# A change to a kernel

A Trainium2 kernel in raw Bass. Each change is traced through the code before it is run; then its result is given, and at the end why.

## The inputs

From the reference program:

~~~python
kernel_name = 'mk_adaln_d1_jaxref_r4_1a3681'
~~~

The reference program's inputs, by name, type and shape:

~~~text
L0_attn_x: float32 [1, 4096, 256]
L0_attn_Wq: float32 [16, 16, 16]
L0_attn_Wp: float32 [256, 256]
L0_attn_bp: float32 [256]
L0_ffn_ln_gamma: float32 [256]
L0_ffn_ln_beta: float32 [256]
L0_ffn_fc1_q: int32 [256, 1024]
L0_ffn_fc1_scales: float32 [2, 1024]
L0_ffn_fc1_bias: float32 [1024]
L0_ffn_fc2_q: int32 [1024, 256]
L0_ffn_fc2_scales: float32 [8, 256]
L0_ffn_fc2_bias: float32 [256]
L0_c: float32 [1, 256]
L0_wmod: float32 [256, 1536]
~~~

## The kernel

This version passes the check below. Parts that the changes do not touch are left out, as marked.

~~~python
from contextlib import ExitStack
import concourse.bass as bass
from concourse import mybir
F32, F16, I32 = mybir.dt.float32, mybir.dt.float16, mybir.dt.int32
ALU = mybir.AluOpType
ACT = mybir.ActivationFunctionType
AX = mybir.AxisListType
P = 128
BANK = 512
N, D = 4096, 256
H, E = 16, 16
F = 1024
EPS = 1e-5
TILES = N // P
HALF = N // 2
DC = D // P
FT = F // P
GT = BANK // P
G = N // BANK
E1 = E + 1
KEEP = E - 2
KAPPA_BITS = 13
REACH = 120.0
Q_HEADS = 4
Q_GROUPS = H // Q_HEADS
GROUPS = G * Q_GROUPS
STEPS = TILES // 2
PAIRS = STEPS * Q_HEADS
S_RING, P_RING, K_RING = 3, 12, 4
K_STEPS = STEPS // 4
K_PAIRS = K_STEPS * Q_HEADS
FILL_K, FILL_Q = 16 * 8, 16 * 10
RSQRT_STEPS = 12
SIZES = [3] * 20 + [2] * 2
ENDS = [sum(SIZES[:r + 1]) for r in range(len(SIZES))]
STARTS = [0] + ENDS[:-1]
UNITS = [0, 0] + [2 - r % 2 for r in range(2, len(SIZES))]
WEIGHED = [sum(UNITS[:r + 1]) for r in range(len(SIZES))]
PLACE_ROUND = range(1, len(SIZES), 2)
SLOTS = len(PLACE_ROUND)
TURN_ATT, PROJECT, TURN_Z2, UP, DOWN = 0, 2, 9, 11, 28
class Scope:
    def __init__(self, ctx, nc, stage):
        self.nc, self.stage, self.stack = nc, stage, ctx.enter_context(ExitStack())
    def take(self, name, words):
        return self.stack.enter_context(self.nc.sbuf_tensor(f"{self.stage}_{name}", [P, words], F32))[:, :]
    def banks(self, name, n):
        return self.stack.enter_context(self.nc.psum_tensor(f"{self.stage}_{name}", [P, n, BANK], F32))[:, :, :]
    def close(self):
        self.stack.close()
def wait(eng, semaphore, value):
    if value > 0:
        eng.wait_ge(semaphore, value)
def rsqrt(dve, y, v, work, step, n):
    shifted, square = work[:, 0, :], work[:, 1, :]
    v_eps = work[:, 2, :]
    k = n * RSQRT_STEPS
    dve.tensor_scalar(v_eps, v, EPS, None, ALU.add).then_inc(step, 1)
    dve.wait_ge(step, k + 1)
    dve.tensor_scalar(shifted.bitcast(I32), v_eps.bitcast(I32), 1, None, ALU.logical_shift_right).then_inc(step, 1)
    dve.wait_ge(step, k + 2)
    dve.tensor_scalar(y.bitcast(I32), shifted.bitcast(I32), -1.0, float(0x5F3759DF), ALU.mult, ALU.add).then_inc(step, 1)
    for i in range(3):
        dve.wait_ge(step, k + (3 + 3 * i))
        dve.tensor_tensor(square, y, y, ALU.mult).then_inc(step, 1)
        dve.wait_ge(step, k + (4 + 3 * i))
        dve.scalar_tensor_tensor(out=square, in0=square, scalar=-0.5, in1=v_eps, op0=ALU.mult, op1=ALU.mult).then_inc(step, 1)
        dve.wait_ge(step, k + (5 + 3 * i))
        dve.scalar_tensor_tensor(out=y, in0=square, scalar=1.5, in1=y, op0=ALU.add, op1=ALU.mult).then_inc(step, 1)
    dve.wait_ge(step, k + RSQRT_STEPS)
def adaln_layer(nc, x, wq_t, wp_t, bp, gamma, beta, fc1_q, fc1_s, fc1_b, fc2_q, fc2_s, fc2_b,
                c_in, wmod, eye, out):
    ctx = ExitStack()
    def sb(name, shape, dt=F32):
        return ctx.enter_context(nc.sbuf_tensor(name, shape, dt))
    def sem(name):
        return ctx.enter_context(nc.semaphore(name))
    with ctx:
        parts_dram = nc.dram_tensor("parts_dram", [2, D, N], F16, kind="Internal").ap()
        shift_dram = nc.dram_tensor("shift_dram", [2, H, N], F16, kind="Internal").ap()
        ident = sb("ident", [P, P])
# ... lines 82 to 84 left out
        w1 = sb("w1", [P, DC, F])
        w2 = sb("w2", [P, FT, D])
        wp = sb("wp", [P, DC, D])
        mod = sb("mod", [P, 6, D])
        mod_col = sb("mod_col", [P, 4])
        bp_ga = sb("bp_ga", [P, D])
        b2_gb = sb("b2_gb", [P, D])
        gamma_col = sb("gamma_col", [P, DC])
        beta_col = sb("beta_col", [P, DC])
        b1_col = sb("b1_col", [P, FT])
        norms = sb("norms", [P, TILES, H])
        shifts = sb("shifts", [P, TILES, H])
        hidden = sb("hidden", [P, FT, BANK])
        z1 = sb("z1", [P, GT, D])
# ... lines 99 to 143 left out
        with nc.Block() as block:
            @block.sync
            def _(sp):
                sp.dma_start(silu_c[:, 0, :], c_in).then_inc(c_loaded, 16)
                sp.dma_start(x_in[:, 0:GT, :], x_v[:, 0:GT, :]).then_inc(x_loaded[0], 16)
                sp.dma_start(wmod_sb, wmod.rearrange("(k p) m -> p k m", p=P)).then_inc(wmod_in, 16)
                sp.dma_start(ident[:, :], eye).then_inc(const_in, 16)
                sp.wait_ge(diag_zero, 1)
                for h in range(H):
                    k, r = divmod(h, H // DC)
                    sp.dma_start(wq_diag[E * r:E * r + E, k, E * r:E * r + E], wq_t[h]).then_inc(wq_in, 16)
                for g in range(1, G):
                    sp.dma_start(x_in[:, GT * g:GT * g + GT, :], x_v[:, GT * g:GT * g + GT, :]).then_inc(x_loaded[g], 16)
                for g in range(G):
                    sp.wait_ge(part_lo, g + 1)
                    for k in range(DC):
                        sp.dma_start(parts_dram[:, k * P:(k + 1) * P, g * BANK:(g + 1) * BANK].rearrange("s p n -> p s n"),
                                     q_parts[:, g % 2, :, k * BANK:(k + 1) * BANK]).then_inc(parts_stored[g % 2], 16)
                for r in range(2):
                    sp.wait_ge(parts_stored[r], 16 * DC * (G // 2))
            @block.gpsimd
            def _(pool):
                pool.memset(wq_diag, 0.0).then_inc(diag_zero, 1)
                pool.memset(ones, 1.0).then_inc(c_step, 1)
                pool.memset(values[:, :, :, E:E1], 1.0).then_inc(ones_set, 1)
                pool.wait_ge(ones_set, 1)
                for b in range(2):
                    pool.memset(keys[64 * b + 32:64 * b + 64, :, :, :], -float(1 << KAPPA_BITS)).then_inc(kappa_set, 1)
                    pool.wait_ge(kappa_set, b + 1)
            @block.scalar
            def _(act):
                act.wait_ge(c_loaded, 16)
                act.activation(silu_c[:, 1, :], silu_c[:, 0, :], ACT.Exp, scale=-1.0).then_inc(c_exp, 1)
                for i in range(3):
                    act.wait_ge(mod_mm, i + 1)
                    act.activation(mod[:, 2 * i:2 * i + 2, :], ps_mod.rearrange("p (s d) -> p s d", s=2), ACT.Copy).then_inc(mod_copied, 1)
                act.wait_ge(col_ready, 2)
                for g in range(G):
                    act.wait_ge(z_turned, g + 1)
                    wait(act, q_tok_mm, g)
                    for k in range(DC):
                        last = act.activation(h_feat[:, k, :], ps_turn[:, k, :], ACT.Identity,
                                              bias=mod_col[:, k:k + 1], scale=mod_col[:, 2 + k:3 + k])
                    last.then_inc(h_ready, 1)
                    if g == 0:
                        act.wait_ge(gains_ready, 1)
                    act.wait_ge(q_feat_mm, g + 1)
                    wait(act, parts_stored[g % 2], (g // 2) * (16 * DC))
                    act.activation(q_parts[:, g % 2, 0, :], ps_qf.rearrange("p k n -> p (k n)"), ACT.Copy, scale=double_gain)\
                       .then_inc(part_hi, 1)
                    act.wait_ge(q_tok_mm, g + 1)
                    act.activation(values[:, g * GT:(g + 1) * GT, :, 0:E],
                                   ps_qt.rearrange("p b (t h e) -> p (b t) h e", h=H, e=E), ACT.Copy).then_inc(v_copied, 1)
                    wait(act, norms_ready, g)
                    act.activation(q_sq, ps_qt.rearrange("p b n -> p (b n)"), ACT.Square).then_inc(sq_ready, 1)
            @block.tensor
            def _(pe):
                pe.wait_ge(wide_ready, 1)
                pe.wait_ge(wmod_in, 16)
                for j in range(4):
                    for k in range(DC):
                        last = pe.matmul(ps_col[:, j:j + 1], wmod_sb[:, k, j * P:(j + 1) * P], silu_c[:, 3, k:k + 1],
                                         start=(k == 0), stop=(k == DC - 1))
                last.then_inc(col_mm, 1)
                for i in range(3):
                    wait(pe, mod_copied, i)
                    for k in range(DC):
                        last = pe.matmul(ps_mod, silu_wide[:, k, :], wmod_sb[:, k, i * BANK:(i + 1) * BANK],
                                         start=(k == 0), stop=(k == DC - 1))
                    last.then_inc(mod_mm, 1)
                pe.wait_ge(const_in, 16)
                pe.wait_ge(wq_in, 16 * H)
                for g in range(G):
                    pe.wait_ge(z_ready, g + 1)
                    wait(pe, h_ready, g)
                    for k in range(DC):
                        for t in range(GT):
                            last = pe.transpose(ps_turn[:, k, t * P:(t + 1) * P], z_tok[:, g % 2, t, k * P:(k + 1) * P], ident[:, :])
                    last.then_inc(z_turned, 1)
                    if g == 0:
                        pe.wait_ge(bound_step, 4)
                        pe.wait_ge(mod_copied, 3)
                        for k in range(DC):
                            last = pe.matmul(ps_mod[:, k * P:(k + 1) * P], bound_wide[:, k, :], wq_abs[:, k, :],
                                             start=True, stop=True)
                        last.then_inc(bound_mm, 1)
                    pe.wait_ge(h_ready, g + 1)
                    wait(pe, part_lo, g)
                    for k in range(DC):
                        last = pe.matmul(ps_qf[:, k, :], wq_diag[:, k, :], h_feat[:, k, :], start=True, stop=True)
                    last.then_inc(q_feat_mm, 1)
                    wait(pe, sq_ready, g)
                    for t in range(GT):
                        for k in range(DC):
                            col = (t % 2) * D + k * P
                            last = pe.matmul(ps_qt[:, t // 2, col:col + P], h_feat[:, k, t * P:(t + 1) * P], wq_diag[:, k, :],
                                             start=True, stop=True)
                    last.then_inc(q_tok_mm, 1)
            @block.vector
            def _(dve):
# ... lines 244 to 252 left out
                def rstd_of(first, last, n):
                    dve.wait_ge(moments_done, last)
                    rsqrt(dve, rstd[:, first * GT:last * GT], moments[:, first * GT:last * GT, 1],
                          rsqrt_work[:, :, 0:(last - first) * GT], rstd_done, n)
                def normalise(g):
                    wait(dve, z_turned, g - 1)
                    for t in range(GT):
                        tile = g * GT + t
# ... lines 261 to 263 left out
                def split(g):
                    dve.wait_ge(part_hi, g + 1)
                    dve.scalar_tensor_tensor(out=q_parts[:, g % 2, 1, :], in0=ps_qf.rearrange("p k n -> p (k n)"), scalar=double_gain,
                                             in1=q_parts[:, g % 2, 0, :], op0=ALU.mult, op1=ALU.subtract).then_inc(part_lo, 1)
                def square_sums(g):
                    dve.wait_ge(sq_ready, g + 1)
                    dve.tensor_reduce(norms[:, g * GT:(g + 1) * GT, :], q_sq.rearrange("p (t h e) -> p t h e", t=GT, h=H),
                                      AX.X, ALU.add).then_inc(norms_ready, 1)
                dve.wait_ge(c_exp, 1)
                dve.tensor_scalar(silu_c[:, 2, :], silu_c[:, 1, :], 1.0, None, ALU.add).then_inc(c_step, 1)
                dve.wait_ge(c_step, 2)
                dve.reciprocal(silu_c[:, 1, :], silu_c[:, 2, :]).then_inc(c_step, 1)
# ... lines 276 to 285 left out
                dve.tensor_copy(mod_col[:, 0:2], ps_col[:, 0:2]).then_inc(col_ready, 1)
                dve.tensor_scalar(mod_col[:, 2:4], ps_col[:, 2:4], 1.0, None, ALU.add).then_inc(col_ready, 1)
                dve.wait_ge(wq_in, 16 * H)
                dve.scalar_tensor_tensor(out=wq_abs, in0=wq_diag, scalar=-1.0, in1=wq_diag, op0=ALU.mult, op1=ALU.max).then_inc(bound_step, 1)
# ... lines 290 to 294 left out
                dve.scalar_tensor_tensor(out=bound[:, 1, :], in0=bound[:, 0, :], scalar=16.0, in1=bound[:, 1, :],
                                         op0=ALU.mult, op1=ALU.add).then_inc(bound_step, 1)
                dve.wait_ge(bound_step, 3)
                for k in range(DC):
# ... lines 299 to 309 left out
                dve.tensor_scalar(gain_bits[:, 1:2], gain_bits[:, 4:5], 2.0, -147.0, ALU.mult, ALU.add)
                dve.tensor_scalar(gain_bits[:, 2:3], gain_bits[:, 4:5], -2.0, 401.0 - KAPPA_BITS, ALU.mult, ALU.add).then_inc(gain_step, 1)
                dve.wait_ge(gain_step, 4)
                dve.tensor_scalar(gains[:, 0:3].bitcast(I32), gain_bits[:, 0:3], 23, None, ALU.logical_shift_left).then_inc(gains_ready, 1)
# ... lines 314 to 374 left out
        FILL_MAX = 16 * 6
        def load_fall(eng, head, slot):
            rows = bass.ds(head * E, E)
            def put(stack, first, parts, src):
                dst = stack[first * E:(first + parts) * E, bass.ds(slot, 1), :].rearrange("s a n -> s (a n)")
                eng.dma_start(dst, src).then_inc(max_stacks, 16)
            def part(s, times):
                return parts_dram[s:s + 1, rows, :].broadcast_to([times, E, N])
# ... lines 383 to 390 left out
        with nc.Block() as block:
            @block.sync
            def _(sp):
                load_keys(sp, 0)
                load_asks(sp, 0, 0)
                load_keys(sp, 1)
                sp.wait_ge(fits_ready, 1)
                with sp.If(sp.value_load(fits[0:1, 0:1], min_val=0, max_val=1) == 0):
                    load_fall(sp, 0, 0)
                    sp.wait_ge(max_stacks, FILL_MAX)
                    load_fall(sp, 1, 1)
                    with sp.Fori(2, H) as h:
                        sp.wait_ge(row_scores, (h - 1) * (2 * TILES) + 1)
                        load_fall(sp, h, h % 2)
                    sp.wait_ge(max_stacks, FILL_MAX * H)
                sp.wait_ge(split_step, 2)
                for part in range(2):
                    sp.dma_start(shift_dram[part].rearrange("(o h) (t n) -> (h t) o n", o=4, n=P),
                                 shift_parts[:, part, :].rearrange("p (o n) -> p o n", o=4)).then_inc(shift_stored, 16)
                sp.wait_ge(shift_stored, 32)
            @block.tensor
            def _(pe):
                pe.wait_ge(top_step, 2)
                pe.transpose(turned[0:H, 0:P], top_wide, ident[:, :]).then_inc(top_turned, 1)
                pe.wait_ge(top_step, 4)
                pe.matmul(ps_half[0][:, 1, 0:H], ones16[0:H, :], top_diag[0:H, :], start=True, stop=True).then_inc(top_bc, 1)
                pe.wait_ge(fits_ready, 1)
                with pe.If(pe.value_load(fits[0:1, 0:1], min_val=0, max_val=1) == 0):
                    with pe.Fori(0, H) as h:
                        with pe.Fori(0, TILES) as t:
                            pe.wait_ge(max_stacks, (h + 1) * FILL_MAX)
                            for half in range(2):
                                pe.wait_ge(half_free[half], h * TILES + (t + 1))
                                for j in range(4 * half, 4 * half + 4):
                                    last = pe.matmul(ps_half[half][:, j % 4, :],
                                                     fall_k[0:64, bass.ds(h % 2, 1), bass.ds(t * P, P)].rearrange("p a n -> p (a n)"),
                                                     fall_q[0:64, bass.ds(h % 2, 1), j * BANK:(j + 1) * BANK].rearrange("p a n -> p (a n)"),
                                                     start=True, stop=True)
                                last.then_inc(row_scores, 1)
                pe.wait_ge(shift_set, 1)
                for o in range(4):
                    last = pe.transpose(turned[:, o * P:(o + 1) * P], shift_now[:, o * P:(o + 1) * P], ident[:, :])
                last.then_inc(shift_turned, 1)
            @block.gpsimd
            def _(pool):
                pool.memset(ones16, 1.0).then_inc(top_step, 1)
                pool.wait_ge(top_step, 1)
            @block.scalar
            def _(act):
                act.wait_ge(guess_step, 1)
                act.activation(shifts[:, :, :], shifts[:, :, :], ACT.Sqrt, scale=4.0).then_inc(root_done, 1)
            @block.vector
            def _(dve):
                dve.wait_ge(top_step, 1)
                dve.tensor_reduce(top_wide, norms[:, :, :].rearrange("p t h -> p h t"), AX.X, ALU.max).then_inc(top_step, 1)
                dve.wait_ge(top_turned, 1)
                dve.tensor_reduce(top_by_head[0:H, :], turned[0:H, 0:P], AX.X, ALU.max).then_inc(top_step, 1)
                dve.wait_ge(top_step, 3)
                dve.tensor_scalar(top_diag[0:H, :], ident[0:H, 0:H], top_by_head[0:H, 0:1], None, ALU.mult).then_inc(top_step, 1)
                dve.wait_ge(top_bc, 1)
                dve.tensor_copy(top_wide, ps_half[0][:, 1, 0:H]).then_inc(top_step, 1)
                dve.wait_ge(top_step, 5)
                dve.tensor_tensor(shifts[:, :, :], norms[:, :, :], top_wide.unsqueeze(1).broadcast_to([P, TILES, H]), ALU.mult).then_inc(guess_step, 1)
                dve.tensor_reduce(peak, top_wide, AX.X, ALU.max).then_inc(top_step, 1)
                dve.wait_ge(top_step, 6)
                dve.tensor_scalar(fits, peak, REACH, None, ALU.is_le).then_inc(fits_ready, 1)
                dve.wait_ge(root_done, 1)
                dve.scalar_tensor_tensor(out=shifts[:, :, :], in0=norms[:, :, :], scalar=2.0, in1=shifts[:, :, :],
                                         op0=ALU.mult, op1=ALU.add).then_inc(guess_step, 1)
                dve.wait_ge(guess_step, 2)
                dve.wait_ge(fits_ready, 1)
                with dve.If(dve.value_load(fits[0:1, 0:1], min_val=0, max_val=1) == 0):
                    for half in range(2):
                        dve.memset(half_max[:, :, half:half + 1], 0.0).then_inc(half_free[half], 1)
                    with dve.Fori(0, H) as h:
                        with dve.Fori(0, TILES) as t:
                            for half in range(2):
                                dve.wait_ge(row_scores, h * (2 * TILES) + t * 2 + (half + 1))
                                dve.tensor_reduce(half_max[:, bass.ds(t, 1), half:half + 1], ps_half[half],
                                                  AX.XY, ALU.max).then_inc(half_free[half], 1)
                        for half in range(2):
                            dve.wait_ge(half_free[half], h * TILES + (TILES + 1))
                        dve.tensor_reduce(shifts[:, :, bass.ds(h, 1)], half_max, AX.X, ALU.max).then_inc(head_max, 1)
                        dve.wait_ge(head_max, h + 1)
                    dve.tensor_scalar(shifts[:, :, :], shifts[:, :, :], exp_scale, None, ALU.mult).then_inc(head_max, 1)
                    dve.wait_ge(head_max, H + 1)
                dve.tensor_scalar(shift_now.rearrange("p (h t) -> p h t", h=H), shifts[:, :, :].rearrange("p t h -> p h t"),
                                  shift_gain, None, ALU.mult).then_inc(shift_set, 1)
                dve.wait_ge(shift_turned, 1)
                dve.tensor_copy(shift_parts[:, 0, :], turned).then_inc(split_step, 1)
                dve.wait_ge(split_step, 1)
                dve.tensor_tensor(shift_parts[:, 1, :], turned, shift_parts[:, 0, :], ALU.subtract).then_inc(split_step, 1)
        a.close()
        a = Scope(ctx, nc, "attend")
        probs = [a.take(f"probs{i}", 2 * BANK).rearrange("p (b n) -> p b n", b=2) for i in range(P_RING)]
        def tok(name):
            return a.take(name, GT * D).rearrange("p (t d) -> p t d", t=GT)
        att, x_now, x1, hid, base = tok("att"), tok("x_now"), tok("x1"), tok("hid"), tok("base")
        att_feat = a.take("att_feat", DC * BANK).rearrange("p (k n) -> p k n", k=DC)
        ffn_in = a.take("ffn_in", DC * BANK).rearrange("p (k n) -> p k n", k=DC)
        half_in = a.take("half_in", 2 * BANK).rearrange("p (r n) -> p r n", r=2)
        half_tanh = a.take("half_tanh", 2 * BANK).rearrange("p (r n) -> p r n", r=2)
        sums_sb = a.take("sums_sb", BANK)
        inverse = a.take("inverse", GT * Q_HEADS).rearrange("p (t h) -> p t h", t=GT)
        st2 = a.take("st2", GT * 6).rearrange("p (t s) -> p t s", t=GT)
        mo2 = a.take("mo2", 2 * GT * 2).rearrange("p (r t s) -> p r t s", r=2, t=GT)
        rs2 = a.take("rs2", 2 * GT).rearrange("p (r t) -> p r t", r=2)
        rsqrt_work2 = a.take("rsqrt_work2", 3 * GT).rearrange("p (s t) -> p s t", s=3)
        (sums_cleared, scores_ready, exps_done, steps_done, sums_copied, sums_turned, inverse_ready,
         group_done) = (sem(n) for n in (
             "sums_cleared", "scores_ready", "exps_done", "steps_done", "sums_copied", "sums_turned",
             "inverse_ready", "group_done"))
        (xn_in, xb_ready, att_turned, af_ready, proj_mm, x1_ready, n_stats, n_mom, n_rstd, z1_ready, scaled, hid_ready,
         base_step, z2_ready, z2_turned, fi_ready, up_mm, half_ready, tanh_done, hidden_ready, down_mm, y_ready, y_stored,
         tail_hidden) = (sem(n) for n in (
             "xn_in", "xb_ready", "att_turned", "af_ready", "proj_mm", "x1_ready", "n_stats", "n_mom", "n_rstd", "z1_ready",
             "scaled", "hid_ready", "base_step", "z2_ready", "z2_turned", "fi_ready", "up_mm", "half_ready", "tanh_done",
             "hidden_ready", "down_mm", "y_ready", "y_stored", "tail_hidden"))
        z2 = z1
        ps_scores = a.banks("scores", 2 * S_RING)
        ps_sums, ps_out = a.banks("sums", 1)[:, 0, :], a.banks("out", 1)[:, 0, :]
        def wide(v):
            return v.unsqueeze(1).broadcast_to([P, GT, D])
        def load_x(eng, o):
            eng.dma_start(x_now, x_v[:, o * GT:(o + 1) * GT, :]).then_inc(xn_in, 16)
        def store_y(eng, o, b):
            tiles = slice(o * GT + 2 * b, o * GT + 2 * b + 2)
            eng.dma_start(out_v[:, tiles, :], base[:, 2 * b:2 * b + 2, :]).then_inc(y_stored, 16)
        with nc.Block() as block:
            @block.sync
            def _(sp):
                load_shifts(sp, 0, 0)
                load_keys(sp, 2)
                load_keys(sp, 3)
                for group in range(1, Q_GROUPS):
                    load_asks(sp, 0, group)
                    load_shifts(sp, 0, group)
                sp.dma_start(w1_int, fc1_q.rearrange("(k p) f -> p k f", p=P)).then_inc(weights_in, 16)
                sp.dma_start(w2_int, fc2_q.rearrange("(k p) f -> p k f", p=P)).then_inc(weights_in, 16)
                sp.dma_start(wp[:, :, :], wp_t.rearrange("(k p) f -> p k f", p=P)).then_inc(weights_in, 16)
                sp.dma_start(w1_scale, fc1_s.partition_broadcast(P)).then_inc(weights_in, 16)
                sp.dma_start(w2_scale, fc2_s.partition_broadcast(P)).then_inc(weights_in, 16)
                sp.dma_start(bp_ga[:, :], bp.partition_broadcast(P)).then_inc(weights_in, 16)
                sp.dma_start(b2_gb[:, :], fc2_b.partition_broadcast(P)).then_inc(weights_in, 16)
                sp.dma_start(gamma_col[:, :], gamma).then_inc(weights_in, 16)
                sp.dma_start(beta_col[:, :], beta).then_inc(weights_in, 16)
                sp.dma_start(b1_col[:, :], fc1_b).then_inc(weights_in, 16)
                load_x(sp, 0)
                for part in range(4 * GROUPS):
                    sp.wait_ge(scores_ready, K_PAIRS * (part + 1))
                    if part + K_RING < 4 * GROUPS:
                        load_keys(sp, part + K_RING)
                    c, within = divmod(part, 4 * Q_GROUPS)
                    if within % 4 == 3 and c + 1 < G:
                        load_asks(sp, c + 1, within // 4)
                        load_shifts(sp, c + 1, within // 4)
                    if within == 0 and c > 1:
                        sp.wait_ge(y_ready, 2 * (c - 2) + 2)
                        store_y(sp, c - 2, 1)
                    if within == 8 and c > 0:
                        sp.wait_ge(x1_ready, 2 * c)
                        load_x(sp, c)
                    if within == 14 and c > 0:
                        sp.wait_ge(y_ready, 2 * (c - 1) + 1)
                        store_y(sp, c - 1, 0)
                sp.wait_ge(y_ready, 2 * (G - 2) + 2)
                store_y(sp, G - 2, 1)
                for b in range(2):
                    sp.wait_ge(y_ready, 2 * (G - 1) + b + 1)
                    store_y(sp, G - 1, b)
                sp.wait_ge(y_stored, 16 * 2 * G)
            @block.gpsimd
            def _(pool):
                pool.wait_ge(w_step, 2)
                for o in range(G):
                    pool.wait_ge(xn_in, 16 * (o + 1))
                    pool.tensor_tensor(x_now, x_now, wide(bp_ga[:, :]), ALU.add).then_inc(xb_ready, 1)
                    pool.wait_ge(hid_ready, o + 1)
                    wait(pool, y_stored, 32 * o)
                    pool.tensor_tensor(base, hid, wide(mod[:, 5, :]), ALU.mult).then_inc(base_step, 1)
                    pool.wait_ge(base_step, 3 * o + 1)
                    pool.tensor_tensor(base, base, wide(b2_gb[:, :]), ALU.add).then_inc(base_step, 1)
                    pool.wait_ge(base_step, 3 * o + 2)
                    pool.tensor_tensor(base, base, x1, ALU.add).then_inc(base_step, 1)
            @block.scalar
            def _(act):
                scale = ctx.enter_context(act.register("exp_scale"))
                act.reg_load(scale, exp_scale[0:1, 0:1].bitcast(I32))
                def tanh(o, f):
                    act.wait_ge(half_ready, FT * o + f + 1)
                    wait(act, hidden_ready, FT * o + f - 1)
                    act.activation(half_tanh[:, f % 2, :], half_in[:, f % 2, :], ACT.Tanh).then_inc(tanh_done, 1)
                tanh_after = {}
                for f in range(FT):
                    group, place = divmod(UP + DC * f + DC - 1, SLOTS)
                    over, r = divmod(PLACE_ROUND[place] + 1, len(SIZES))
                    tanh_after[group + over, ENDS[r] - 1] = f
                for gg in range(GROUPS):
                    c, group = divmod(gg, Q_GROUPS)
                    for p in range(PAIRS):
                        n = gg * PAIRS + p
                        act.wait_ge(scores_ready, n + 1)
                        if n % Q_HEADS == 0 and n >= P_RING:
                            act.wait_ge(steps_done, (n - P_RING) // Q_HEADS + 1)
                        slot = n % S_RING
                        act.activation(probs[n % P_RING], ps_scores[:, 2 * slot:2 * slot + 2, :], ACT.Exp, scale=scale)\
                           .then_inc(exps_done, 1)
                        if c > 0 and (group, p) in tanh_after:
                            tanh(c - 1, tanh_after[group, p])
                o = G - 1
                for f in range(FT):
                    act.wait_ge(up_mm, FT * o + f + 1)
                    act.activation(hidden[:, f, :], ps_scores[:, f % 4, :], ACT.Silu, bias=b1_col[:, f:f + 1]).then_inc(tail_hidden, 1)
            @block.tensor
            def _(pe):
                pe.wait_ge(kappa_set, 2)
                def scores(gg, p):
                    n = gg * PAIRS + p
                    c, group = divmod(gg, Q_GROUPS)
                    j, hq = divmod(p, Q_HEADS)
                    part = n // K_PAIRS
                    if n % K_PAIRS == 0:
                        pe.wait_ge(k_in[part % K_RING], FILL_K * (part // K_RING + 1))
                    if p == 0:
                        pe.wait_ge(q_in[group], FILL_Q * (c + 1))
                    wait(pe, exps_done, n - S_RING + 1)
                    for b in range(2):
                        rows, col = slice(64 * b, 64 * b + 64), (j % K_STEPS) * P
                        last = pe.matmul(ps_scores[:, 2 * (n % S_RING) + b, :], keys[rows, part % K_RING, hq, col:col + P],
                                         asks[rows, group * Q_HEADS + hq, :], start=True, stop=True)
                    last.then_inc(scores_ready, 1)
                def weigh(gg, unit):
                    j, b = divmod(unit, 2)
                    if unit == 0:
                        pe.wait_ge(sums_cleared, 1) if gg == 0 else pe.wait_ge(group_done, gg)
                    if b == 0:
                        pe.wait_ge(exps_done, gg * PAIRS + Q_HEADS * (j + 1))
                    for hq in range(Q_HEADS):
                        n = gg * PAIRS + Q_HEADS * j + hq
                        last = pe.matmul(ps_sums[32 * hq:32 * hq + E1, :], values[:, j + STEPS * b, (gg % Q_GROUPS) * Q_HEADS + hq, :],
# ... lines 631 to 638 left out
                def turn_att(o, k, bank):
                    for t in range(GT):
                        last = pe.transpose(bank[:, t * P:(t + 1) * P], att[:, t, k * P:(k + 1) * P], ident[:, :])
                    last.then_inc(att_turned, 1)
                def project(t, to):
                    for k in range(DC):
                        last = pe.matmul(to, att_feat[:, k, t * P:(t + 1) * P], wp[:, k, :], start=(k == 0), stop=(k == DC - 1))
                    last.then_inc(proj_mm, 1)
                def turn_z2(k, bank):
                    for t in range(GT):
                        last = pe.transpose(bank[:, t * P:(t + 1) * P], z2[:, t, k * P:(k + 1) * P], ident[:, :])
                    last.then_inc(z2_turned, 1)
                def up(f, k, bank):
                    last = pe.matmul(bank, w1[:, k, f * P:(f + 1) * P], ffn_in[:, k, :], start=(k == 0), stop=(k == DC - 1))
                    if k == DC - 1:
                        last.then_inc(up_mm, 1)
                def down(t, f, to):
                    last = pe.matmul(to, hidden[:, f, t * P:(t + 1) * P], w2[:, f, :], start=(f == 0), stop=(f == FT - 1))
                    if f == FT - 1:
                        last.then_inc(down_mm, 1)
                def out_piece(o, s):
                    if TURN_ATT <= s < TURN_ATT + DC:
                        k = s - TURN_ATT
                        if k == 0:
                            wait(pe, y_ready, 2 * o)
                            pe.wait_ge(group_done, Q_GROUPS * o + 2)
                        else:
# ... lines 666 to 668 left out
                    elif PROJECT <= s < PROJECT + GT:
# ... lines 670 to 673 left out
                        elif t == 2:
                            pe.wait_ge(x1_ready, 2 * o + 1)
                        project(t, ps_out[:, (t % 2) * D:(t % 2 + 1) * D])
                    elif TURN_Z2 <= s < TURN_Z2 + DC:
                        k = s - TURN_Z2
                        pe.wait_ge(z2_ready, o + 1) if k == 0 else pe.wait_ge(fi_ready, 2 * o + 1)
                        turn_z2(k, ps_out)
                    elif UP <= s < UP + DC * FT:
                        f, k = divmod(s - UP, DC)
                        if s == UP:
                            pe.wait_ge(w_step, 6 + FT)
                            pe.wait_ge(fi_ready, 2 * o + 2)
                        elif k == 0:
                            pe.wait_ge(half_ready, FT * o + f)
                        up(f, k, ps_out)
                    elif DOWN <= s < DOWN + GT * FT // 2:
                        t, pair = divmod(s - DOWN, FT // 2)
                        if s == DOWN:
                            pe.wait_ge(half_ready, FT * o + FT)
                        if t == 0:
                            pe.wait_ge(hidden_ready, FT * o + 2 * pair + 2)
                        elif t == 2 and pair == 0:
                            pe.wait_ge(y_ready, 2 * o + 1)
                        for f in (2 * pair, 2 * pair + 1):
                            down(t, f, ps_out[:, (t % 2) * D:(t % 2 + 1) * D])
                for gg in range(GROUPS):
                    c, group = divmod(gg, Q_GROUPS)
                    for r in range(len(SIZES)):
                        for p in range(STARTS[r], ENDS[r]):
                            scores(gg, p)
                        if r == 0 and gg > 0:
                            for unit in range(WEIGHED[-1], 2 * STEPS):
                                weigh(gg - 1, unit)
                        if r == 1 and gg > 0:
                            turn_sums(gg - 1)
                        for unit in range(WEIGHED[r] - UNITS[r], WEIGHED[r]):
                            weigh(gg, unit)
                        if r in PLACE_ROUND and c > 0:
                            out_piece(c - 1, group * SLOTS + r // 2)
                for unit in range(WEIGHED[-1], 2 * STEPS):
                    weigh(GROUPS - 1, unit)
                turn_sums(GROUPS - 1)
                o = G - 1
                pe.wait_ge(group_done, GROUPS)
                for k in range(DC):
                    turn_att(o, k, ps_scores[:, k, :])
                for t in range(GT):
                    if t == 0:
                        pe.wait_ge(af_ready, 2 * o + 2)
                    project(t, ps_scores[:, 2 + t // 2, (t % 2) * D:(t % 2 + 1) * D])
                pe.wait_ge(z2_ready, o + 1)
                for k in range(DC):
                    turn_z2(k, ps_scores[:, 4 + k, :])
                pe.wait_ge(fi_ready, 2 * o + 2)
                for f in range(FT):
                    if f >= 4:
                        pe.wait_ge(tail_hidden, f - 3)
                    for k in range(DC):
                        up(f, k, ps_scores[:, f % 4, :])
                for t in range(GT):
                    for f in range(FT):
                        if t == 0:
                            pe.wait_ge(tail_hidden, f + 1)
                        down(t, f, ps_scores[:, 4 + t // 2, (t % 2) * D:(t % 2 + 1) * D])
            @block.vector
            def _(dve):
                def copy_sums(gg):
                    dve.wait_ge(steps_done, STEPS * (gg + 1))
                    dve.tensor_copy(sums_sb, ps_sums).then_inc(sums_copied, 1)
                def divide(gg):
                    c, group = divmod(gg, Q_GROUPS)
                    turned = ps_sums.rearrange("p (t h e) -> p t h e", t=GT, h=Q_HEADS)
                    dve.wait_ge(sums_turned, gg + 1)
                    dve.reciprocal(inverse, turned[:, :, :, E]).then_inc(inverse_ready, 1)
                    dve.wait_ge(inverse_ready, gg + 1)
                    if c > 0 and group == 0:
                        dve.wait_ge(att_turned, 2 * c)
                    cols = slice(group * Q_HEADS * E, (group + 1) * Q_HEADS * E)
                    dve.tensor_tensor(att[:, :, cols].rearrange("p t (h e) -> p t h e", h=Q_HEADS), turned[:, :, :, 0:E],
                                      inverse.unsqueeze(3).broadcast_to([P, GT, Q_HEADS, E]), ALU.mult).then_inc(group_done, 1)
                def take_att(o, k, bank):
                    dve.wait_ge(att_turned, 2 * o + k + 1)
                    dve.tensor_copy(att_feat[:, k, :], bank).then_inc(af_ready, 1)
                def residual(o, b, bank):
                    dve.wait_ge(proj_mm, GT * o + 2 * b + 2)
                    if b == 0:
                        dve.wait_ge(xb_ready, o + 1)
                        wait(dve, base_step, 3 * o)
                    dve.tensor_tensor(x1[:, 2 * b:2 * b + 2, :], bank.rearrange("p (t d) -> p t d", d=D),
                                      x_now[:, 2 * b:2 * b + 2, :], ALU.add).then_inc(x1_ready, 1)
                def stats_of(src, r, n):
                    for t in range(GT):
                        last = dve.bn_stats(st2[:, t, :], src[:, t, :])
                    last.then_inc(n_stats, 1)
                    dve.wait_ge(n_stats, n + 1)
                    for t in range(GT):
                        last = dve.bn_aggr(mo2[:, r, t, :], st2[:, t, :])
                    last.then_inc(n_mom, 1)
                    dve.wait_ge(n_mom, n + 1)
                    rsqrt(dve, rs2[:, r, :], mo2[:, r, :, 1], rsqrt_work2, n_rstd, n)
                def first_norm(o):
                    dve.wait_ge(x1_ready, 2 * o + 2)
                    stats_of(x1, 0, 2 * o)
                    wait(dve, z2_turned, 2 * o)
                    for t in range(GT):
                        last = dve.tensor_scalar(z1[:, t, :], x1[:, t, :], mo2[:, 0, t, 0:1], rs2[:, 0, t:t + 1], ALU.subtract, ALU.mult)
                    last.then_inc(z1_ready, 1)
                def second_norm(o):
                    dve.wait_ge(z1_ready, o + 1)
                    wait(dve, base_step, 3 * o)
                    dve.tensor_tensor(hid, z1[:, :, :], wide(mod[:, 4, :]), ALU.mult).then_inc(scaled, 1)
                    dve.wait_ge(scaled, o + 1)
                    dve.tensor_tensor(hid, hid, wide(mod[:, 3, :]), ALU.add).then_inc(hid_ready, 1)
                    dve.wait_ge(hid_ready, o + 1)
                    stats_of(hid, 1, 2 * o + 1)
                    for t in range(GT):
                        last = dve.tensor_scalar(z2[:, t, :], hid[:, t, :], mo2[:, 1, t, 0:1], rs2[:, 1, t:t + 1], ALU.subtract, ALU.mult)
                    last.then_inc(z2_ready, 1)
                def take_z2(o, k, bank):
                    dve.wait_ge(z2_turned, 2 * o + k + 1)
                    dve.tensor_scalar(ffn_in[:, k, :], bank, gamma_col[:, k:k + 1], beta_col[:, k:k + 1],
                                      ALU.mult, ALU.add).then_inc(fi_ready, 1)
                def take_up(o, f):
                    dve.wait_ge(up_mm, FT * o + f + 1)
                    dve.tensor_scalar(half_in[:, f % 2, :], ps_out, b1_col[:, f:f + 1], 0.5, ALU.add, ALU.mult).then_inc(half_ready, 1)
                def finish_hidden(o, f):
                    dve.wait_ge(tanh_done, FT * o + f + 1)
                    dve.scalar_tensor_tensor(out=hidden[:, f, :], in0=half_tanh[:, f % 2, :], scalar=1.0, in1=half_in[:, f % 2, :],
                                             op0=ALU.add, op1=ALU.mult).then_inc(hidden_ready, 1)
                def finish_y(o, b, bank):
                    dve.wait_ge(down_mm, GT * o + 2 * b + 2)
                    dve.wait_ge(base_step, 3 * o + 3)
                    dve.tensor_tensor(base[:, 2 * b:2 * b + 2, :], bank.rearrange("p (t d) -> p t d", d=D),
                                      base[:, 2 * b:2 * b + 2, :], ALU.add).then_inc(y_ready, 1)
                def after_piece(o, s):
                    if TURN_ATT <= s < TURN_ATT + DC:
# ... lines 810 to 822 left out
                def after_tanh(o, s):
                    if UP <= s < UP + DC * FT and (s - UP) % DC == DC - 1:
                        finish_hidden(o, (s - UP) // DC)
# ... lines 826 to 830 left out
                dve.wait_ge(mod_step, 2)
                dve.tensor_scalar(sign, sign, -1.0, None, ALU.add).then_inc(mod_step, 1)
                dve.tensor_tensor(negated, negated, gates, ALU.max).then_inc(mod_step, 1)
                dve.wait_ge(mod_step, 4)
                dve.scalar_tensor_tensor(out=gates, in0=negated, scalar=0.25, in1=sign, op0=ALU.max, op1=ALU.mult).then_inc(mod_step, 1)
                dve.tensor_scalar(mod[:, 4, :], mod[:, 4, :], 1.0, None, ALU.add).then_inc(mod_step, 1)
                dve.wait_ge(mod_step, 6)
                dve.tensor_scalar(sign[:, 0, :], mod[:, 5, :], 0.5, None, ALU.mult).then_inc(mod_step, 1)
                dve.wait_ge(mod_step, 7)
                def weights():
                    dve.wait_ge(weights_in, 160)
                    dve.tensor_tensor(bp_ga[:, :], bp_ga[:, :], mod[:, 2, :], ALU.mult).then_inc(w_step, 1)
                    dve.tensor_tensor(b2_gb[:, :], b2_gb[:, :], sign[:, 0, :], ALU.mult).then_inc(w_step, 1)
                    for k in range(DC):
                        dve.tensor_tensor(wp[:, k, :], wp[:, k, :], mod[:, 2, :], ALU.mult).then_inc(w_step, 1)
                    dve.scalar_tensor_tensor(out=w1[:, :, :], in0=w1_int, scalar=-128.0, in1=w1_scale,
                                             op0=ALU.add, op1=ALU.mult).then_inc(w_step, 1)
                    dve.scalar_tensor_tensor(out=w2[:, :, :], in0=w2_int, scalar=-128.0, in1=w2_scale,
                                             op0=ALU.add, op1=ALU.mult).then_inc(w_step, 1)
                def gate_weights():
                    dve.wait_ge(w_step, 6)
                    for k in range(FT):
                        dve.tensor_tensor(w2[:, k, :], w2[:, k, :], sign[:, 0, :], ALU.mult).then_inc(w_step, 1)
                    dve.wait_ge(w_step, 6 + FT)
                for gg in range(GROUPS):
                    c, group = divmod(gg, Q_GROUPS)
                    if gg > 0:
                        copy_sums(gg - 1)
                        divide(gg - 1)
                    if gg == 1:
                        weights()
                    if gg == 2:
                        gate_weights()
                    if c > 0:
                        for s in range(group * SLOTS, (group + 1) * SLOTS):
                            after_piece(c - 1, s)
                            after_tanh(c - 1, s)
                copy_sums(GROUPS - 1)
                divide(GROUPS - 1)
                o = G - 1
                for k in range(DC):
                    take_att(o, k, ps_scores[:, k, :])
                for b in range(2):
                    residual(o, b, ps_scores[:, 2 + b, :])
                first_norm(o)
                second_norm(o)
                for k in range(DC):
                    take_z2(o, k, ps_scores[:, 4 + k, :])
                for b in range(2):
                    finish_y(o, b, ps_scores[:, 4 + b, :])
_INS = ['L0_attn_x', 'L0_attn_Wq', 'L0_attn_Wp', 'L0_attn_bp', 'L0_ffn_ln_gamma', 'L0_ffn_ln_beta', 'L0_ffn_fc1_q',
        'L0_ffn_fc1_scales', 'L0_ffn_fc1_bias', 'L0_ffn_fc2_q', 'L0_ffn_fc2_scales', 'L0_ffn_fc2_bias', 'L0_c', 'L0_wmod']
def kernel(**inputs):
    import numpy as np
    import concourse.bacc as bacc
    from concourse.bass_utils import run_bass_kernel_spmd
    arrays = {name: np.ascontiguousarray(inputs[name]) for name in _INS}
    arrays["L0_attn_Wq"] = np.ascontiguousarray(arrays["L0_attn_Wq"].transpose(0, 2, 1))
    arrays["L0_attn_Wp"] = np.ascontiguousarray(arrays["L0_attn_Wp"].T)
    for name in ("L0_c", "L0_ffn_ln_gamma", "L0_ffn_ln_beta", "L0_ffn_fc1_bias"):
        arrays[name] = np.ascontiguousarray(arrays[name].reshape(-1, P).T)
    arrays["eye"] = np.eye(P, dtype=np.float32)
    nc = bacc.Bacc("TRN2", target_bir_lowering=False, num_devices=1)
    args = [nc.dram_tensor(name, a.shape, mybir.dt.from_np(a.dtype), kind="ExternalInput").ap() for name, a in arrays.items()]
    out = nc.dram_tensor("out", (1, N, D), F32, kind="ExternalOutput").ap()
    adaln_layer(nc, *args, out)
    result = run_bass_kernel_spmd(nc, [arrays], core_ids=[0])
    return result.results[0]["out"]
~~~

## The check

Each version is built for the chip and then run in the instruction-level simulator with its race detector on. The run must end, and the outputs must be finite and agree with the reference within bounds. A version can fail by a data race, a semaphore race, a deadlock, NaN or inf, wrong values, a read of memory that it has not written, or a refusal by the build. The simulator fills memory that was never written with NaN and refuses most reads of bytes that still belong to an earlier tile.

## Change 1, to the kernel above

~~~diff
--- before.py
+++ after.py
@@ -502,10 +502,10 @@
              "inverse_ready", "group_done"))
         (xn_in, xb_ready, att_turned, af_ready, proj_mm, x1_ready, n_stats, n_mom, n_rstd, z1_ready, scaled, hid_ready,
          base_step, z2_ready, z2_turned, fi_ready, up_mm, half_ready, tanh_done, hidden_ready, down_mm, y_ready, y_stored,
-         tail_hidden) = (sem(n) for n in (
+         tail_turned, tail_in, tail_up, tail_hidden, tail_down, tail_base) = (sem(n) for n in (
              "xn_in", "xb_ready", "att_turned", "af_ready", "proj_mm", "x1_ready", "n_stats", "n_mom", "n_rstd", "z1_ready",
              "scaled", "hid_ready", "base_step", "z2_ready", "z2_turned", "fi_ready", "up_mm", "half_ready", "tanh_done",
-             "hidden_ready", "down_mm", "y_ready", "y_stored", "tail_hidden"))
+             "hidden_ready", "down_mm", "y_ready", "y_stored", "tail_turned", "tail_in", "tail_up", "tail_hidden", "tail_down", "tail_base"))
         z2 = z1
         ps_scores = a.banks("scores", 2 * S_RING)
         ps_sums, ps_out = a.banks("sums", 1)[:, 0, :], a.banks("out", 1)[:, 0, :]
@@ -565,6 +565,8 @@
                 for o in range(G):
                     pool.wait_ge(xn_in, 16 * (o + 1))
                     pool.tensor_tensor(x_now, x_now, wide(bp_ga[:, :]), ALU.add).then_inc(xb_ready, 1)
+                    if o == G - 1:
+                        break
                     pool.wait_ge(hid_ready, o + 1)
                     wait(pool, y_stored, 32 * o)
                     pool.tensor_tensor(base, hid, wide(mod[:, 5, :]), ALU.mult).then_inc(base_step, 1)
@@ -597,10 +599,15 @@
                            .then_inc(exps_done, 1)
                         if c > 0 and (group, p) in tanh_after:
                             tanh(c - 1, tanh_after[group, p])
-                o = G - 1
-                for f in range(FT):
-                    act.wait_ge(up_mm, FT * o + f + 1)
-                    act.activation(hidden[:, f, :], ps_scores[:, f % 4, :], ACT.Silu, bias=b1_col[:, f:f + 1]).then_inc(tail_hidden, 1)
+                for half in range(2):
+                    cols = slice(half * D, (half + 1) * D)
+                    act.wait_ge(tail_turned, half + 1)
+                    for k in range(DC):
+                        act.activation(ffn_in[:, k, cols], ps_scores[:, 4, k * D:(k + 1) * D], ACT.Identity,
+                                       bias=beta_col[:, k:k + 1], scale=gamma_col[:, k:k + 1]).then_inc(tail_in, 1)
+                    for f in range(FT):
+                        act.wait_ge(tail_up, FT * half + f + 1)
+                        act.activation(hidden[:, f, cols], ps_scores[:, f % 4, 0:D], ACT.Silu, bias=b1_col[:, f:f + 1]).then_inc(tail_hidden, 1)
             @block.tensor
             def _(pe):
                 pe.wait_ge(kappa_set, 2)
@@ -720,21 +727,31 @@
                 for t in range(GT):
                     if t == 0:
                         pe.wait_ge(af_ready, 2 * o + 2)
-                    project(t, ps_scores[:, 2 + t // 2, (t % 2) * D:(t % 2 + 1) * D])
-                pe.wait_ge(z2_ready, o + 1)
-                for k in range(DC):
-                    turn_z2(k, ps_scores[:, 4 + k, :])
-                pe.wait_ge(fi_ready, 2 * o + 2)
-                for f in range(FT):
-                    if f >= 4:
-                        pe.wait_ge(tail_hidden, f - 3)
+                    project(t, [ps_scores[:, 2, :], ps_out][t // 2][:, (t % 2) * D:(t % 2 + 1) * D])
+                for half in range(2):
+                    cols = slice(half * D, (half + 1) * D)
+                    pe.wait_ge(z2_ready, o + half + 1)
+                    wait(pe, tail_in, DC * half)
                     for k in range(DC):
-                        up(f, k, ps_scores[:, f % 4, :])
-                for t in range(GT):
+                        for t in range(2):
+                            last = pe.transpose(ps_scores[:, 4, k * D + t * P:k * D + (t + 1) * P],
+                                                z2[:, 2 * half + t, k * P:(k + 1) * P], ident[:, :])
+                    last.then_inc(tail_turned, 1)
+                    pe.wait_ge(tail_in, DC * (half + 1))
                     for f in range(FT):
-                        if t == 0:
-                            pe.wait_ge(tail_hidden, f + 1)
-                        down(t, f, ps_scores[:, 4 + t // 2, (t % 2) * D:(t % 2 + 1) * D])
+                        wait(pe, tail_hidden, FT * half + f - 3)
+                        for k in range(DC):
+                            last = pe.matmul(ps_scores[:, f % 4, 0:D], w1[:, k, f * P:(f + 1) * P], ffn_in[:, k, cols],
+                                             start=(k == 0), stop=(k == DC - 1))
+                        last.then_inc(tail_up, 1)
+                    for t in range(2):
+                        for f in range(FT):
+                            if t == 0:
+                                pe.wait_ge(tail_hidden, FT * half + f + 1)
+                            last = pe.matmul([ps_scores[:, 5, :], ps_out][half][:, t * D:(t + 1) * D],
+                                             hidden[:, f, (2 * half + t) * P:(2 * half + t + 1) * P], w2[:, f, :],
+                                             start=(f == 0), stop=(f == FT - 1))
+                    last.then_inc(tail_down, 1)
             @block.vector
             def _(dve):
                 def copy_sums(gg):
@@ -870,14 +887,52 @@
                 o = G - 1
                 for k in range(DC):
                     take_att(o, k, ps_scores[:, k, :])
-                for b in range(2):
-                    residual(o, b, ps_scores[:, 2 + b, :])
-                first_norm(o)
-                second_norm(o)
-                for k in range(DC):
-                    take_z2(o, k, ps_scores[:, 4 + k, :])
-                for b in range(2):
-                    finish_y(o, b, ps_scores[:, 4 + b, :])
+                def wide2(v):
+                    return v.unsqueeze(1).broadcast_to([P, 2, D])
+                def stats_of_half(src, half, r):
+                    n = 2 * o + 2 * half + r
+                    tiles = range(2 * half, 2 * half + 2)
+                    for t in tiles:
+                        last = dve.bn_stats(st2[:, t, :], src[:, t, :])
+                    last.then_inc(n_stats, 1)
+                    dve.wait_ge(n_stats, n + 1)
+                    for t in tiles:
+                        last = dve.bn_aggr(mo2[:, r, t, :], st2[:, t, :])
+                    last.then_inc(n_mom, 1)
+                    dve.wait_ge(n_mom, n + 1)
+                    pair = slice(2 * half, 2 * half + 2)
+                    rsqrt(dve, rs2[:, r, pair], mo2[:, r, pair, 1], rsqrt_work2[:, :, pair], n_rstd, n)
+                def scaled_half(to, src, half, r):
+                    for t in range(2 * half, 2 * half + 2):
+                        last = dve.tensor_scalar(to[:, t, :], src[:, t, :], mo2[:, r, t, 0:1], rs2[:, r, t:t + 1], ALU.subtract, ALU.mult)
+                    return last
+                dve.wait_ge(z2_turned, 2 * o)
+                dve.wait_ge(base_step, 3 * o)
+                for half in range(2):
+                    pair = slice(2 * half, 2 * half + 2)
+                    residual(o, half, [ps_scores[:, 2, :], ps_out][half])
+                    dve.wait_ge(x1_ready, 2 * o + half + 1)
+                    stats_of_half(x1, half, 0)
+                    scaled_half(z1, x1, half, 0).then_inc(z1_ready, 1)
+                    dve.wait_ge(z1_ready, o + half + 1)
+                    dve.tensor_tensor(hid[:, pair, :], z1[:, pair, :], wide2(mod[:, 4, :]), ALU.mult).then_inc(scaled, 1)
+                    dve.wait_ge(scaled, o + half + 1)
+                    dve.tensor_tensor(hid[:, pair, :], hid[:, pair, :], wide2(mod[:, 3, :]), ALU.add).then_inc(hid_ready, 1)
+                    dve.wait_ge(hid_ready, o + half + 1)
+                    stats_of_half(hid, half, 1)
+                    scaled_half(z2, hid, half, 1).then_inc(z2_ready, 1)
+                dve.wait_ge(y_stored, 32 * o)
+                for half in range(2):
+                    pair = slice(2 * half, 2 * half + 2)
+                    dve.tensor_tensor(base[:, pair, :], hid[:, pair, :], wide2(mod[:, 5, :]), ALU.mult).then_inc(tail_base, 1)
+                    dve.wait_ge(tail_base, 3 * half + 1)
+                    dve.tensor_tensor(base[:, pair, :], base[:, pair, :], wide2(b2_gb[:, :]), ALU.add).then_inc(tail_base, 1)
+                    dve.wait_ge(tail_base, 3 * half + 2)
+                    dve.tensor_tensor(base[:, pair, :], base[:, pair, :], x1[:, pair, :], ALU.add).then_inc(tail_base, 1)
+                    dve.wait_ge(tail_base, 3 * half + 3)
+                    dve.wait_ge(tail_down, half + 1)
+                    dve.tensor_tensor(base[:, pair, :], [ps_scores[:, 5, :], ps_out][half].rearrange("p (t d) -> p t d", d=D),
+                                      base[:, pair, :], ALU.add).then_inc(y_ready, 1)
 _INS = ['L0_attn_x', 'L0_attn_Wq', 'L0_attn_Wp', 'L0_attn_bp', 'L0_ffn_ln_gamma', 'L0_ffn_ln_beta', 'L0_ffn_fc1_q',
         'L0_ffn_fc1_scales', 'L0_ffn_fc1_bias', 'L0_ffn_fc2_q', 'L0_ffn_fc2_scales', 'L0_ffn_fc2_bias', 'L0_c', 'L0_wmod']
 def kernel(**inputs):
~~~

### Trace

**Step 1. Hunks in order.**
- Semaphores: five are added: `tail_turned`, `tail_in`, `tail_up`, `tail_down`, `tail_base`.
- Pool: at `o == G - 1` only the `x_now` add remains; three `base` operations go.
- ACT tail: two halves of 256 columns; it writes `ffn_in` from bank 4, then `hidden` from banks 0 to 3.
- PE tail: projection goes to bank 2 and `ps_out`; transposes to bank 4; up to banks 0 to 3; down to bank 5 and `ps_out`.
- DVE tail: residual, both norms, then `base` and the last add, all per half.

**Step 2. Names and counts.** Both tuples list the six tail names in the same order, so each binding is right. The core has 256 semaphores, of which some are reserved. The full total cannot be formed, since declarations are left out, but growth is five. No SBUF or PSUM tensor is added.

**Step 3. Can the projection overwrite live `ps_out` data?** `project(2, ...)` and `project(3, ...)` now write `ps_out`, last read by the final `finish_y` of o=6. The tail has no direct `y_ready` wait. SLOTS is 11, so four groups cover s=0..43, and DOWN+16=44: every piece of o=6 lies inside the loop. `after_piece` is partly left out. Its calls precede `divide(GROUPS - 1)` on DVE, a strict FIFO queue, and PE does `pe.wait_ge(group_done, GROUPS)` first. The divide's completion follows the earlier read, so that wait closes it.

**Step 4. Projection to residual.** proj_mm is 28 before the tail. Half 0 waits for 4*7+2=30 and reads bank 2; half 1 waits for 32 and reads `ps_out`. PE may write `ps_out` while DVE reads bank 2, which is a different bank. The start of t=3 clears bits over the bank of t=2, but t=2 has already ended its group and data stay.

**Step 5. DVE counts.** With o=7, n_stats, n_mom and the rsqrt groups stand at 14. The half loop uses n=14, 15, 16, 17, and the waits are n+1 and 12n+1 up to 12n+12. x1_ready goes 15, 16; z1_ready, scaled, hid_ready and z2_ready go 8, 9. Each wait uses `o + half + 1` or `2 * o + half + 1`. They agree.

**Step 6. Shapes in the half norm.** `rs2[:, r, pair]`, `mo2[:, r, pair, 1]` and `rsqrt_work2[:, :, pair]` give [P,2], [P,2] and [P,3,2]; `work[:, 0, :]` is [P,2]. Reuse of the same work columns for r=1 follows the final wait of the r=0 rsqrt. `st2` is rewritten for r=1 only after n_mom was awaited. No mismatch.

**Step 7. Does `z2 = z1` break half processing?** Half 0 writes z1 tiles 0 and 1, the multiply reads them, `dve.wait_ge(scaled, 8)` completes it, and only later is z2 written there. PE then reads tiles 0 and 1 while DVE writes tiles 2 and 3. The old readers, the transposes of o=6, are closed by `dve.wait_ge(z2_turned, 2 * o)`, value 14, which PE reaches in the loop.

**Step 8. Pool hazards.** Old Pool reads of `hid` and `x1` end by base_step 21, awaited as `dve.wait_ge(base_step, 3 * o)`. Pool makes exactly 21 with its early exit. Its last `x_now` add still raises xb_ready to 8, which residual half 0 awaits. The removed waits for base_step 24 are gone with `finish_y`, so nothing hangs there.

**Step 9. Bank 4.** PE waits for z2_ready 8, transposes four blocks: k=0 at 0 and 128, k=1 at 256 and 384. ACT waits tail_turned 1 and reads 256 columns per k, raising tail_in to 2. PE then waits 2. In half 1 it waits for 2 before rewriting bank 4 and for 4 before using the result. No overlap of reader and writer.

**Step 10. ACT operands.** Scale and bias are [P,1] columns, legal for ACTIVATE, which computes `func(scale * in + bias)`; this equals the old gamma multiply and beta add. The columns arrived by DMA; DVE awaited weights_in 160, and DVE to PE to ACT semaphores carry that order to ACT. Old readers of `ffn_in` are PE matmuls issued and completed before tail_turned, since the Trainium skill's tensor page says matmuls complete in program order. DVE's older writes to it were awaited by PE through fi_ready.

**Step 11. Up banks.** In half 0, f=0..3 take banks 0 to 3. Banks 0 and 1 were read by `take_att`, awaited through af_ready 16; bank 2 by residual half 0, which precedes z2_ready 8 on DVE; bank 3 only by old Exps, ordered before group_done. f=4 waits tail_hidden 1, f=7 waits 4. In half 1, f=0 waits 5, which is ACT's read of bank 0 for half 0 f=4; f=3 waits 8; f=4 waits 9. ACT awaits tail_up 1..8, then 9..16. Every reuse waits for its last reader.

**Step 12. Hidden and down.** Half 0 down waits tail_hidden 1..8 and reads columns 0..255; half 1 waits 9..16 and reads 256..511. ACT's half 1 writes are disjoint from PE's half 0 reads. Old `hidden` readers were earlier PE matmuls. Down half 0 goes to bank 5, free since the Exps. Is half 1's `ps_out` still being read? PE awaited z2_ready 9, which follows residual half 1 on DVE. Closed. Each t runs its eight f values whole before the next start in the same bank.

**Step 13. Base and stores.** `dve.wait_ge(y_stored, 32 * o)` is 224, fourteen stores at 16. SP issues `store_y(G - 2, 1)` after y_ready 14, before any tail wait, so no cycle arises. Tail stores need y_ready 15, raised after this wait, so 224 cannot be met by a wrong DMA. tail_base runs 1, 2, 3 then 4, 5, 6, matching waits `3 * half + 1..3`. The last add reads one PSUM operand after tail_down 1 or 2; SP's store b reads the two tiles finished by y_ready 15+b, while DVE writes only the other pair.

**Step 14. Do bank 5 and `ps_out` meet at the end?** While DVE reads bank 5, PE may work on banks 0 to 4 or `ps_out`, and ACT on 0 to 4. Different banks throughout.

**Step 15. Values and cycles.** The formula `hid * mod 5 + b2_gb + x1` is Pool's own. `b2_gb` was final after the w_step waits on DVE. DVE finishes both norms without awaiting PE's half 0 downs, while PE and ACT alternate on satisfiable counts, so there is no cycle.

**Step 16. Weighing.** No fault was found. The riskiest new access is the write of `ps_out` by `project` at t=2; `pe.wait_ge(group_done, GROUPS)`, reached through DVE's in-order queue, closes it. The remaining risk lies in the lines left out. The forecast is a pass.

Verdict before the run: it passes the check (chance of passing: 90 in 100).

### Result

The version passed the check. It also gave the right result on a Trainium2 chip.

## Why change 1 passed

A near version failed with a data race:

~~~text
PsumBankConflict: PSUM bank conflict (core 0): PE WRITE(attend_scores) and the earlier DVE READ(attend_scores) both use PSUM bank 3, partitions 0-31, and nothing orders them: the earlier instruction is DVE instruction #857 and engine PE is only synchronized with DVE instructions through #856.
Prior Instruction I-20598 : DVE TensorTensor wait:S[proj_mm]>=32 out=[dt.float32@attend_x1_set+512:[[1024, 128], [1, 512]]] in=[dt.float32@attend_scores_set+1536:[[3072, 128], [1, 512]], dt.float32@attend_x_now_set+512:[[1024, 128], [1, 512]]] op=AluOpType.add  update:S[x1_ready]++1
[cut]
~~~

From that version to this one:

~~~diff
--- before.py
+++ after.py
@@ -728,5 +728,5 @@
                     if t == 0:
                         pe.wait_ge(af_ready, 2 * o + 2)
-                    project(t, ps_scores[:, 2 + t // 2, (t % 2) * D:(t % 2 + 1) * D])
+                    project(t, [ps_scores[:, 2, :], ps_out][t // 2][:, (t % 2) * D:(t % 2 + 1) * D])
                 for half in range(2):
                     cols = slice(half * D, (half + 1) * D)
@@ -911,5 +911,5 @@
                 for half in range(2):
                     pair = slice(2 * half, 2 * half + 2)
-                    residual(o, half, ps_scores[:, 2 + half, :])
+                    residual(o, half, [ps_scores[:, 2, :], ps_out][half])
                     dve.wait_ge(x1_ready, 2 * o + half + 1)
                     stats_of_half(x1, half, 0)
~~~

The easiest place to break was the second projection pair. DVE reads it in `residual(o, 1, ...)` only after it has issued half 0's `z2_ready`. PE starts half 0's up matmuls on `pe.wait_ge(z2_ready, o + half + 1)` (8) and `tail_in` 2. Neither says that the second residual is done.

In the near version that residual read bank 3. The message names it: DVE #857, waiting `proj_mm` 32 and reading `attend_scores` at word 1536 (3 × 512), while PE is synchronized only through #856. The PE write, cut from the message, is likely half 0's `f = 3` matmul into `ps_scores[:, f % 4, 0:D]`. Its `wait(pe, tail_hidden, ...)` has value 0 and emits nothing.

Here `[ps_scores[:, 2, :], ps_out][t // 2]`, with the matching residual operand, moves that pair to `ps_out`. Bank 2 is safe, because its residual precedes `z2_ready` 8. PE next writes `ps_out` in half 1's down, after `z2_ready` 9, which DVE raises after the second residual.

The deciding rule is that PE may rewrite a bank, in the quadrants that another engine reads, only once it is ordered after that reader, here by a semaphore. The simulator's check that printed this message enforces it, and the Trainium skill's PSUM page gives it per bank and quadrant.

The trace in hindsight. The forecast was right. Steps 11 and 12 together decided it: bank 3 has no tail reader before `f = 3`, and `ps_out` is rewritten only after `z2_ready` 9. Recounted: 7 + 1 + 1 = 9, and half 1's `f = 0` waits 8 − 3 = 5, ACT's read of bank 0 at half 0's `f = 4`. Step 16 put the risk at the t=2 write of `ps_out`; the near run shows that the tighter place was the second residual's read against half 0's up matmuls, which step 11 closed for bank 3 and step 12 for `ps_out`. Step 3 rested partly on the left-out `after_piece`; the pass settles that doubt for the simulator, and the chip gave the right result.

To carry over. When a tail is split into halves that overlap across engines, check for each PSUM bank that the semaphore PE awaits before rewriting it follows the last read of that bank by either half, not only the half being started.
